# A change to a kernel

A Trainium2 kernel in raw Bass. Each change is traced through the code before it is run; then its result is given, and at the end why.

## The inputs

From the reference program:

~~~python
kernel_name = 'mk_gnn_ffn_d1_gnn_r8_678a8a'
~~~

The reference program's inputs, by name, type and shape:

~~~text
x: float32 [6250, 256]
src: int32 [100000]
dst: int32 [100000]
L0_gnn_w_in: float32 [256, 256]
L0_gnn_b_in: float32 [256]
L0_gnn_ln1_g: float32 [2, 256]
L0_gnn_ln1_b: float32 [2, 256]
L0_gnn_ln2_g: float32 [2, 256]
L0_gnn_ln2_b: float32 [2, 256]
L0_gnn_wq: float32 [2, 256, 256]
L0_gnn_bq: float32 [2, 256]
L0_gnn_wk: float32 [2, 256, 256]
L0_gnn_bk: float32 [2, 256]
L0_gnn_wv: float32 [2, 256, 256]
L0_gnn_bv: float32 [2, 256]
L0_gnn_wo: float32 [2, 256, 256]
L0_gnn_bo: float32 [2, 256]
L0_gnn_w1: float32 [2, 256, 1024]
L0_gnn_b1: float32 [2, 1024]
L0_gnn_w2: float32 [2, 1024, 256]
L0_gnn_b2: float32 [2, 256]
L0_ffn_attention_mask: float32 [8, 1, 1, 512]
L0_ffn_wr: float32 [256, 1]
L0_ffn_br: float32 [1]
L0_ffn_w1: float32 [256, 1024]
L0_ffn_b1: float32 [1024]
L0_ffn_w2: float32 [1024, 256]
L0_ffn_b2: float32 [256]
~~~

## The kernel

This version passes the check below. Parts that the changes do not touch are left out, as marked.

~~~python
from contextlib import ExitStack
import concourse.bass as bass
from concourse import mybir
ALU = mybir.AluOpType
ACT = mybir.ActivationFunctionType
AX = mybir.AxisListType
F32 = mybir.dt.float32
BF16 = mybir.dt.bfloat16
I32 = mybir.dt.int32
P = 128
N, D = 6250, 256
E = 100000
H, DH = 8, 32
FF = 1024
# ... lines 15 to 20 left out
BLOCKS = -(-N // P)
LAST = N - (BLOCKS - 1) * P
G = 8
# ... lines 24 to 26 left out
SC = -(-STEPS // P)
ENDS = 2 * STEPS
ETILES = ENDS // P
assert ENDS % P == 0
MERGES = ETILES + BLOCKS - 1
KV = 2 * D
QC = D + 2 * H
SELW = P + 2
ZM = 40
PAD_DST = 50000
class Phase(ExitStack):
    def __init__(self, nc):
        super().__init__()
        self.nc, self.semaphores = nc, []
# ... lines 41 to 49 left out
class Progress:
    def __init__(self, nc, ctx, name, lanes):
        self.sems = [ctx.semaphore(f"{name}_{i}") for i in range(lanes)]
        self.base = [0] * lanes
        self.steps = ()
    def begin(self, steps):
        self.steps = tuple(steps)
        self.place = {s: i + 1 for i, s in enumerate(self.steps)}
        assert len(self.place) == len(self.steps)
        self.told = [0] * len(self.sems)
    def end(self, turns):
        for i, t in enumerate(turns):
            self.base[i] += t * len(self.steps)
    def at(self, turn, step):
        lane, k, c = turn
        value = self.base[lane] + c * len(self.steps) + self.place[step]
        return value if k is None else k * len(self.steps) + value
    def wait(self, eng, turn, step, beside=None):
        if beside is not None:
            wait_beside(eng, beside, self.sems[turn[0]], self.at(turn, step))
        else:
            eng.wait_ge(self.sems[turn[0]], self.at(turn, step))
    def last_of(self, *steps):
        return max(steps, key=lambda s: self.place[s])
    def wait_turn(self, eng, turn, beside=None):
        lane, k, c = turn
        value = self.base[lane] + c * len(self.steps)
        value = value if k is None else k * len(self.steps) + value
        if beside is not None:
            wait_beside(eng, beside, self.sems[lane], value)
        else:
            eng.wait_ge(self.sems[lane], value)
    def tick(self, ins, turn, step):
        lane = turn[0]
        assert self.steps[self.told[lane] % len(self.steps)] == step, (step, self.steps[self.told[lane] % len(self.steps)])
        self.told[lane] += 1
        ins.then_inc(self.sems[lane], 1)
        return ins
def wait_beside(eng, plain, sem, value):
    if not isinstance(value, int):
        value = eng.to_reg(value)
        eng.wait_ge(plain, 1)
    eng.wait_ge(sem, value)
def bc(ap, shape):
    return ap.broadcast_to(shape)
def plan_steps(nc, src, dst, dram, keep):
    with Phase(nc) as ctx:
        def sb(name, shape, dt=F32):
            return ctx.enter_context(nc.sbuf_tensor("plan_" + name, shape, dt))
        def ps(name, shape, dt=F32):
            return ctx.enter_context(nc.psum_tensor("plan_" + name, shape, dt))
        def sem(name):
            return ctx.semaphore("plan_" + name)
# ... lines 103 to 113 left out
        step = sb("step", [P, SC])
# ... lines 115 to 137 left out
        last = sb("last", [P, SC, P])
# ... lines 139 to 142 left out
        pt = [ps(f"pt{i}", [P, 3, P]) for i in range(2)]
# ... lines 144 to 162 left out
        s_first = sem("first")
# ... lines 164 to 179 left out
        def _(dve):
            def link(ins, name=None):
                ins.then_inc(s_v, 1)
# ... lines 183 to 238 left out
            link(v.tensor_tensor(last[:, :, 0:P - 1], dg[:, :, 0:P - 1], dg[:, :, 1:P], ALU.not_equal), "last")
# ... lines 240 to 242 left out
            for j in range(SC):
                dve.wait_ge(s_turned, j + 1)
                v.tensor_copy(tab_i[:, j * P:(j + 1) * P], pt[j % 2][:, 0, :]).then_inc(s_taken, 1)
                v.tensor_copy(tab_c[:, j * P:(j + 1) * P], pt[j % 2][:, 1, :]).then_inc(s_taken, 1)
                v.tensor_copy(tab_l[:, j * P:(j + 1) * P], pt[j % 2][:, 2, :]).then_inc(s_taken, 1)
# ... lines 248 to 266 left out
        at = count["at"]
        @block.gpsimd
        def _(pool):
# ... lines 270 to 282 left out
            g.indirect_dma_start(eg[:, :], None, dram["ends"][0:ENDS].rearrange("(t p) -> t p", p=P),
                                 bass.IndirectOffsetOnAxis(ap=etile_i[:, 0:1], axis=0)).then_inc(s_egather, 16)
        @block.sync
        def _(sp):
# ... lines 287 to 312 left out
            sp.dma_start(dram["last"], tab_l[:, :]).then_inc(s_store, 16)
# ... lines 314 to 318 left out
        def _(pe):
# ... lines 320 to 323 left out
            pe.wait_ge(s_v, at["last"])
            for j in range(SC):
# ... lines 326 to 329 left out
                t.transpose(pt[j % 2][:, 2, :], last[:, j, :], keep["ident"][:, :]).then_inc(s_turned, 1)
# ... lines 331 to 333 left out
            t.transpose(pe3[:, :], erel[:, :], keep["ident"][:, :]).then_inc(s_eturn, 1)
def constants(nc, keep):
    with Phase(nc) as ctx:
# ... lines 337 to 342 left out
        def _(pool):
            g = nc.gpsimd
            g.memset(keep["ident"][:, :], 0.0).then_inc(s_a, 1)
# ... lines 346 to 354 left out
            nc.vector.tensor_copy(keep["part"][:, :], part_i[:, :])
# ... lines 356 to 359 left out
QBUFS = 2
ABUFS = 4
def later(turn, n):
    lane, k, c = turn
    g = 4 * c + lane + n
    return (g % 4, k, g // 4)
def is_first(turn):
    return turn[1] is None and turn[0] == 0 and turn[2] == 0
def edge_pass(nc, layer, dram, keep):
    with Phase(nc) as ctx:
        def sb(name, shape, dt=F32):
            return ctx.enter_context(nc.sbuf_tensor(f"edge{layer}_{name}", shape, dt))
        def ps(name, shape, dt=F32):
            return ctx.enter_context(nc.psum_tensor(f"edge{layer}_{name}", shape, dt))
        def sem(name):
            return ctx.semaphore(f"edge{layer}_{name}")
        acc, ends, qc = keep["acc"], keep["ends"], keep["qc"]
        kv = sb("kv", [P, 2, G, KV])
# ... lines 378 to 381 left out
        last = sb("last", [P, 4, G])
# ... lines 383 to 400 left out
        s_row = [[sem(f"rows{i}_{j}") for j in range(G)] for i in range(2)]
        dve_p = Progress(nc, ctx, f"edge{layer}_dve", 4)
        act_p = Progress(nc, ctx, f"edge{layer}_act", 4)
        pe_p = Progress(nc, ctx, f"edge{layer}_pe", 4)
        dve_steps = ["spread"]
# ... lines 406 to 413 left out
        def fill(sems, depth, turn):
            lane, k, c = turn
            if depth == 4:
                return sems[lane], (16 * (c + 1) if k is None else k * 16 + 16 * (c + 1))
            n = 2 * c + lane // 2
            return sems[lane % 2], (16 * (n + 1) if k is None else k * 32 + 16 * (n + 1))
# ... lines 420 to 429 left out
        def number(turn, scale):
            lane, k, c = turn
            g = (4 * c + lane) * scale
            return g if k is None else k * (4 * scale) + g
        block = ctx.enter_context(nc.Block())
        @block.sync
        def _(sp):
# ... lines 437 to 443 left out
            def load_rel(turn, wait=True):
                if wait:
                    dve_p.wait(sp, later(turn, -2), "spread", beside=s_clear)
# ... lines 447 to 449 left out
            def load_rest(turn, wait=True):
                if wait:
                    before = later(turn, -4)
                    dve_p.wait(sp, before, f"value{PAIRS - 1}", beside=s_clear)
                    act_p.wait(sp, before, f"ends{G - 1}", beside=s_clear)
                slot = turn[0]
                s = s_table[slot]
                for tab, name in ((col, "col"), (last, "last")):
                    sp.dma_start(tab[:, slot, :], dram[name][:, bass.ds(number(turn, G), G)]).then_inc(s, 16)
# ... lines 459 to 461 left out
            def load_flags(turn, wait=True):
                if wait:
                    dve_p.wait(sp, later(turn, -2), "top", beside=s_clear)
                s = fill(s_flags, 2, turn)[0]
                for w in range(2):
                    rows = dram["flags"][w][bass.ds(number(turn, G), G), :].unsqueeze(1)
                    sp.dma_start(flags[:, turn[0] % 2, w, :], bc(rows, [G, H, P])).then_inc(s, 16)
# ... lines 469 to 493 left out
        def _(pool):
            def rows(turn, first=False):
                lane = turn[0] % 2
                for j in range(G):
                    if j == 0:
                        wait_beside(pool, s_clear, *fill(s_idx, 4, turn))
                    if not first:
                        pe_p.wait(pool, later(turn, -2), f"sums{j}", beside=s_clear)
                    nc.gpsimd.indirect_dma_start(
                        kv[:, lane, j, :], None, dram["kv"],
                        bass.IndirectOffsetOnAxis(ap=idx[:, turn[0], j:j + 1], axis=0)).then_inc(s_row[lane][j], 16)
# ... lines 505 to 512 left out
        def _(dve):
# ... lines 514 to 518 left out
            def spread_of(turn, first=False):
                if not first:
                    pe_p.wait(dve, later(turn, -2), f"q{PAIRS - 1}")
# ... lines 522 to 524 left out
            def table(turn, times=3):
                lane, k, c = turn
                value = 48 * (c + 1)
                dve.wait_ge(s_table[lane], value if k is None else k * 48 + value)
            def body(turn, first=False, end=False):
                before = None if first else later(turn, -1)
                for what, m in WEAVE:
                    lane = turn[0] % 2
                    if what == "product":
                        pe_p.wait(dve, turn, f"q{m}")
# ... lines 535 to 552 left out
            def scan_up(turn):
# ... lines 554 to 556 left out
                dve.wait_ge(s_flags[lane % 2], value if k is None else k * 64 + value)
                pe_p.wait(dve, turn, "score_t")
                dve_p.tick(v.tensor_tensor_scan(up[:, :], flags[:, lane % 2, 0, :], pst, -BIG, ALU.add, ALU.max),
                           turn, "up")
            def rest(turn, what, m, earliest=False):
# ... lines 562 to 566 left out
                elif what == "weigh":
                    table(turn)
                    pe_p.wait(dve, turn, "max_t")
# ... lines 570 to 573 left out
                elif what == "tail":
                    if not earliest:
                        pe_p.wait(dve, later(turn, -1), f"sums{2 * m + 1}")
# ... lines 577 to 580 left out
                    if m == 0:
                        act_p.wait(dve, turn, "weights")
# ... lines 583 to 592 left out
        def _(pe):
            t = nc.tensor
            pe.wait_ge(s_clear, 1 + ABUFS)
            def q_at(turn, m):
                if m == 0:
                    lane, k, c = turn
                    value = 48 * (c + 1)
                    wait_beside(pe, s_clear, s_table[lane], value if k is None else k * 48 + value)
# ... lines 601 to 603 left out
            def spread_q(turn, m, at, first=False):
# ... lines 605 to 608 left out
                elif not first:
                    dve_p.wait(pe, later(turn, -1), f"product{m + PAIRS - QBUFS}")
                for j in (2 * m, 2 * m + 1):
                    mm = t.matmul(psq[m % QBUFS][:, j % 2, :], spread[:, turn[0] % 2, j * P:(j + 1) * P],
                                  qc[:, bass.ds(at[j % 2], D)], start=True, stop=True)
                pe_p.tick(mm, turn, f"q{m}")
            def body(turn, first=False, end=False):
                for what, m in WEAVE:
# ... lines 617 to 625 left out
                    elif what == "turn":
                        dve_p.wait(pe, turn, f"score{PAIRS - 1}", beside=s_clear)
# ... lines 628 to 630 left out
            def rest(turn, what, m, earliest=False):
                lane = turn[0] % 2
                if what == "top":
                    dve_p.wait(pe, turn, "top", beside=s_clear)
                    pe_p.tick(t.transpose(psm, top[:, :], keep["ident"][0:G * H, 0:G * H]), turn, "max_t")
                elif what == "tail":
                    dve_p.wait(pe, turn, f"value{m}")
                    for j in (2 * m, 2 * m + 1):
                        if j >= ABUFS:
                            act_p.wait(pe, turn, f"ends{j - ABUFS}")
                        elif not earliest:
                            act_p.wait(pe, later(turn, -1), f"ends{j + G - ABUFS}")
# ... lines 643 to 656 left out
        def _(act):
# ... lines 658 to 662 left out
            def rest(turn, what, m, places, earliest=False):
                lane = turn[0] % 2
                if what == "top":
                    lane_, k, c = turn
                    value = 48 * (c + 1)
                    wait_beside(act, s_clear, s_table[lane_], value if k is None else k * 48 + value)
# ... lines 669 to 673 left out
                elif what == "tail":
                    if m + 1 < PAIRS:
                        places[m + 1] = columns_at(turn, m + 1)
                    for j in (2 * m, 2 * m + 1):
                        at = places[m][j % 2]
                        if j > 0 or not earliest:
                            act_p.wait(act, turn if j else later(turn, -1), f"acc{(j - 1) % G}")
                        pe_p.wait(act, turn, f"sums{j}")
# ... lines 682 to 694 left out
def merge_ends(nc, layer, dram, keep):
    with Phase(nc) as ctx:
        def sb(name, shape, dt=F32):
            return ctx.enter_context(nc.sbuf_tensor(f"merge{layer}_{name}", shape, dt))
        def ps(name, shape, dt=F32):
            return ctx.enter_context(nc.psum_tensor(f"merge{layer}_{name}", shape, dt))
        def sem(name):
            return ctx.semaphore(f"merge{layer}_{name}")
        ends, qc, ident = keep["ends"], keep["qc"], keep["ident"]
# ... lines 704 to 709 left out
        part = sb("part", [P, 2, QC - D + H])
        rows = sb("rows", [P, ETILES * QC])
        one_hot = sb("one_hot", [P, 2, P])
        eregs = sb("eregs", [1, P, 2], I32)
        pt = [ps(f"t{i}", [P, 512]) for i in range(2)]
# ... lines 715 to 720 left out
        dve_p = Progress(nc, ctx, f"merge{layer}_dvep", 2)
        pe_p = Progress(nc, ctx, f"merge{layer}_pep", 2)
# ... lines 723 to 732 left out
        def number(turn):
            lane, k, c = turn
            return 2 * c + lane if k is None else k * 2 + (2 * c + lane)
# ... lines 736 to 741 left out
        def _(dve):
            v = nc.vector
            def link(ins, name=None):
                ins.then_inc(s_v, 1)
# ... lines 746 to 778 left out
            def body(turn):
                lane = turn[0]
                pe_p.wait_turn(dve, turn)
# ... lines 782 to 785 left out
                pe_p.wait(dve, turn, "summed")
# ... lines 787 to 792 left out
        at = count["at"]
# ... lines 794 to 798 left out
        def _(pe):
# ... lines 800 to 802 left out
            for u in range(ETILES):
# ... lines 804 to 806 left out
                t.transpose(pt[u % 2][:, 0:P], ends[:, 0, cut], ident[:, :])
                t.transpose(pt[u % 2][:, P:D], ends[:, 1, cut], ident[:, :])
                for i, row in enumerate((ends[0:H, 2, cut], closing[:, cut], up[:, cut])):
                    mm = t.transpose(pt[u % 2][:, D + i * H:D + (i + 1) * H], row, ident[0:H, 0:H])
                mm.then_inc(s_turned, 1)
            pe.wait_ge(s_v, at[f"row{ETILES - 1}"])
            pe.wait_ge(s_regs, 16)
            def body(turn):
                lane = turn[0]
                at_ = pe.value_load(eregs[0:1, bass.ds(number(turn), 1), 0:1], min_val=0, max_val=(ETILES - 1) * QC)
                dve_p.wait(pe, turn, "one_hot")
                pe_p.tick(t.matmul(pm[lane][:, :], one_hot[:, lane, :], rows[:, bass.ds(at_, QC)],
                                   start=True, stop=True), turn, "summed")
            pairs_of(pe, body)
# ... lines 821 to 838 stand in the diff
        def sb(name, shape, dt=F32):
            return ctx.enter_context(nc.sbuf_tensor(f"{kind}_{name}", shape, dt))
        def ps(name, shape, dt=F32):
            return ctx.enter_context(nc.psum_tensor(f"{kind}_{name}", shape, dt))
        def sem(name):
            return ctx.semaphore(f"{kind}_{name}")
        acc, qc, ident, self_ = keep["acc"], keep["qc"], keep["ident"], keep["self"]
        x = sb("x", [P, 2, D])
        h = sb("h", [P, 2, D])
        xn = sb("xn", [P, 2, D])
        xt = sb("xt", [P, 2, D])
        st = sb("st", [P, 2, 6])
        mv = sb("mv", [P, 2, 2])
        var = sb("var", [P, 2, 1])
        minus_half = sb("minus_half", [P, 2, 1])
        half_bits = sb("half_bits", [P, 2, 1], I32)
        yy = sb("yy", [P, 2, 1])
# ... lines 856 to 861 stand in the diff
            n = vec.shape[0] // P
            t = sb(name, [P, n])
            loads.append((t[:, :], vec.rearrange("(c p) -> p c", p=P)))
            return t
        def row_of(name, vec, into=None):
            n = vec.shape[0]
            t = sb(name, [P, n]) if into is None else into
            loads.append((t[:, 0:n] if into is None else into, vec.partition_broadcast(P)))
            return t
        def mat_of(name, mat, into=None):
            c = mat.shape[0] // P
            t = sb(name, [P, c, mat.shape[1]])[:, :, :] if into is None else into
# ... lines 874 to 878 left out
        if kind != "last":
# ... lines 880 to 886 left out
            kv_out = sb("kv_out", [P, 2, KV])
        if kind != "first":
# ... lines 889 to 892 left out
            w_2 = mat_of("w_2", a["L0_gnn_w2"][layer])
# ... lines 894 to 898 left out
            ab = sb("ab", [P, 2, 3, P])
            agg = sb("agg", [P, 2, D])
            zm = sb("zm", [P, 2, 2 * H])
# ... lines 902 to 906 left out
            z2 = sb("z2", [P, 2, H])
            has = sb("has", [P, 2, H])
            hid = sb("hid", [P, 2, FF])
        if kind == "last":
            f_1 = mat_of("f_1", a["L0_ffn_w1"])
            f_b1 = col_of("f_b1", a["L0_ffn_b1"])
            f_2 = mat_of("f_2", a["L0_ffn_w2"])
            f_b2 = row_of("f_b2", a["L0_ffn_b2"])
# ... lines 915 to 920 stand in the diff
        s_h = [sem(f"h{i}") for i in range(2)]
        s_v = [sem(f"v{i}") for i in range(2)]
        s_hout = [sem(f"h_out{i}") for i in range(2)]
        s_kvout = [sem(f"kv_out{i}") for i in range(2)]
        def norm_steps(tag):
            return [f"{tag}_{s}" for s in
                    ["stats", "moments", "var", "minus_half", "bits", "guess"] +
                    [f"{x}{n}" for n in range(NEWTON) for x in ("square", "newton")] + ["normed"]]
        dve_steps = {
            "norm_in": norm_steps("in"), "project_in": ["h"], "norm_q": norm_steps("q"),
            "qkv_out": ["kv", "q", "qk", "self"],
            "sums_in": ["h_b", "agg", "zm", "top", "has", "below_m", "below_s"],
            "merge": ["z_scaled", "e_has", "z_sum", "z_inv", "by", "agg_scaled", "v_scaled", "merged"],
            "attended": ["attended"],
            "norm_ff": norm_steps("ff") + ["h_b2"] + (["h_x"] if kind == "last" else []),
            "ffn_out": ["ffn"], "norm_out": norm_steps("out"),
# ... lines 937 to 977 stand in the diff
            b = (2 * c + lane) * scale
            return b if k is None else k * (2 * scale) + b
        def landed(eng, sems, turn, beside=None):
            lane, k, c = turn
            value = 16 * (c + 1) if k is None else k * 16 + 16 * (c + 1)
            if beside is None:
                eng.wait_ge(sems[lane], value)
            else:
                wait_beside(eng, beside, sems[lane], value)
        def stored_before(eng, sems, turn):
            lane, k, c = turn
            if k is not None or c > 0:
                eng.wait_ge(sems[lane], 16 * c if k is None else k * 16 + 16 * c)
        block = ctx.enter_context(nc.Block())
        @block.sync
        def _(sp):
            def load(turn, first=False, rows=P):
                lane = turn[0]
                before = later(turn, -2)
                at = bass.ds(number(turn, P), rows)
                full = bass.ds(number(turn, P), P)
                if kind != "middle":
                    if not first:
                        dve_p.wait(sp, before, "in_normed" if kind == "first" else "h_x", beside=s_zero)
                    sp.dma_start(x[0:rows, lane, :], a["x"][at, :]).then_inc(s_x[lane], 16)
                if kind != "first":
                    if not first:
# ... lines 1005 to 1032 stand in the diff
                    landed(sp, s, (0, None, BLOCKS // 2))
                    landed(sp, s, (1, None, BLOCKS // 2 - 1))
        @block.gpsimd
        def _(pool):
            with nc.allow_non_contiguous_dma(reason="biases and gains as columns"):
                for tile_, source in loads:
                    pool.dma_start(tile_, source).then_inc(s_weights, 16)
        @block.vector
        def _(dve):
            v = nc.vector
            def step(ins, turn, name):
                dve_p.tick(ins, turn, name)
                dve_p.wait(dve, turn, name)
            def norm(turn, rows, tag):
                i = turn[0]
                dve_p.tick(v.bn_stats(out=st[:, i, :], in_=rows), turn, f"{tag}_stats")
                dve_p.wait(dve, turn, f"{tag}_stats", beside=s_weights)
# ... lines 1050 to 1057 left out
                for n in range(NEWTON):
                    step(v.scalar_tensor_tensor(out=yy[:, i, :], in0=rs[:, i, :], scalar=minus_half[:, i, 0:1],
                                                in1=rs[:, i, :], op0=ALU.mult, op1=ALU.mult),
                         turn, f"{tag}_square{n}")
                    step(v.scalar_tensor_tensor(out=rs[:, i, :], in0=yy[:, i, :], scalar=1.5, in1=rs[:, i, :],
                                                op0=ALU.add, op1=ALU.mult), turn, f"{tag}_newton{n}")
                step(v.tensor_scalar(xn[:, i, :], rows, mv[:, i, 0:1], rs[:, i, 0:1], ALU.subtract, ALU.mult),
                     turn, f"{tag}_normed")
            def heads(ap):
                return ap.rearrange("p (h d) -> p h d", h=H)
            def per_head(ap):
                return bc(ap.unsqueeze(2), [P, H, DH])
            def do(turn, stage):
                i = turn[0]
# ... lines 1072 to 1077 stand in the diff
                    pe_p.wait(dve, turn, "in_p")
                    step(v.tensor_tensor(hi, prod, b_in[:, :], ALU.add), turn, "h")
                elif stage == "norm_q":
                    norm(turn, hi, "q")
                elif stage == "qkv_out":
                    pe_p.wait(dve, turn, "qkv")
                    stored_before(dve, s_kvout, turn)
                    q = qc[:, bass.ds(number(turn, QC), D)]
                    dve_p.tick(v.tensor_tensor(kv_out[:, i, :], ph[i][:, D:3 * D], b_qkv[:, D:3 * D], ALU.add),
                               turn, "kv")
                    step(v.tensor_tensor(q, ph[i][:, 0:D], b_qkv[:, 0:D], ALU.add), turn, "q")
                    dve_p.tick(v.tensor_tensor(tmp[:, i, :], q, kv_out[:, i, 0:D], ALU.mult), turn, "qk")
                    dve_p.wait(dve, turn, "qk", beside=s_weights)
                    step(v.tensor_reduce(self_[:, bass.ds(number(turn, H), H)], heads(tmp[:, i, :]), AX.X, ALU.add),
                         turn, "self")
                elif stage == "sums_in":
                    landed(dve, s_h, turn)
                    if kind == "middle":
                        stored_before(dve, s_hout, turn)
                    dve_p.tick(v.tensor_tensor(hi, h_in[:, i, :], b_o[:, :], ALU.add), turn, "h_b")
                    pe_p.wait(dve, turn, "acc_t")
# ... lines 1099 to 1108 stand in the diff
                    step(v.tensor_scalar(has[:, i, :], z, 0.5, None, ALU.is_ge), turn, "has")
                    dve_p.tick(v.tensor_tensor(dd[:, i, 0:H], m, mx[:, i, :], ALU.subtract), turn, "below_m")
                    dve_p.tick(v.tensor_tensor(dd[:, i, H:2 * H], own, mx[:, i, :], ALU.subtract), turn, "below_s")
                elif stage == "merge":
                    def both(ap):
                        return ap.rearrange("p (c h) -> p c h", c=2)
                    z, m = zm[:, i, 0:H], zm[:, i, H:2 * H]
                    act_p.wait(dve, turn, "exp")
                    dve_p.tick(v.tensor_tensor(zz[:, i, :], z, ee[:, i, 0:H], ALU.mult), turn, "z_scaled")
                    step(v.tensor_tensor(both(eh[:, i, :]), both(ee[:, i, :]), bc(has[:, i, :].unsqueeze(1), [P, 2, H]),
                                         ALU.mult), turn, "e_has")
                    step(v.tensor_tensor(z2[:, i, :], zz[:, i, :], ee[:, i, H:2 * H], ALU.add), turn, "z_sum")
                    step(v.reciprocal(zz[:, i, :], z2[:, i, :]), turn, "z_inv")
                    step(v.tensor_tensor(both(zm[:, i, :]), both(eh[:, i, :]), bc(zz[:, i, :].unsqueeze(1), [P, 2, H]),
# ... lines 1123 to 1129 left out
                elif stage == "attended":
                    pe_p.wait(dve, turn, "attend")
                    step(v.tensor_tensor(hi, hi, prod, ALU.add), turn, "attended")
                elif stage == "norm_ff":
                    norm(turn, hi, "ff")
                    step(v.tensor_tensor(hi, hi, b_2[:, :], ALU.add), turn, "h_b2")
                    if kind == "last":
                        landed(dve, s_x, turn)
                        dve_p.tick(v.tensor_tensor(hi, hi, xi, ALU.add), turn, "h_x")
                elif stage == "ffn_out":
                    pe_p.wait(dve, turn, "ffn_2")
                    if kind == "last":
                        dve_p.wait(dve, turn, "h_x")
                        step(v.tensor_tensor(tmp[:, i, :], hi, prod, ALU.add), turn, "ffn")
                    else:
                        step(v.tensor_tensor(hi, hi, prod, ALU.add), turn, "ffn")
# ... lines 1146 to 1164 stand in the diff
            blocks_of(dve, do)
        @block.tensor
        def _(pe):
            t = nc.tensor
            def turn_rows(turn, rows, name):
                for half in range(2):
                    mm = t.transpose(pt[turn[0]][:, half * P:(half + 1) * P], rows[:, half * P:(half + 1) * P],
                                     ident[:, :])
                pe_p.tick(mm, turn, name)
            def project(turn, w, name):
                for half in range(2):
                    mm = t.matmul(pt[turn[0]][:, D:2 * D], xt[:, turn[0], half * P:(half + 1) * P], w[:, half, :],
                                  start=(half == 0), stop=(half == 1))
                pe_p.tick(mm, turn, name)
            def hidden(turn, w, name):
                i = turn[0]
                for c in range(FF // P):
                    for half in range(2):
                        mm = t.matmul(ph[i][:, c * P:(c + 1) * P], w[:, half, c * P:(c + 1) * P],
# ... lines 1184 to 1194 stand in the diff
                i = turn[0]
                if stage in ("norm_in", "norm_q", "norm_ff", "norm_out"):
# ... lines 1197 to 1203 stand in the diff
                    act_p.wait(pe, turn, "q_x")
                    for at, n in ((0, 512), (512, D)):
                        for half in range(2):
# ... lines 1207 to 1218 stand in the diff
                elif stage == "attend":
                    act_p.wait(pe, turn, "agg_x")
                    project(turn, w_o, "attend")
                elif stage == "ffn_1":
# ... lines 1223 to 1234 stand in the diff
        def _(act):
            s = nc.scalar
            def do(turn, stage):
                i = turn[0]
                if stage in ("norm_in", "norm_out", "turn_agg"):
                    tag = {"norm_in": "in", "norm_out": "out", "turn_agg": "agg"}[stage]
                    pe_p.wait(act, turn, f"{tag}_t")
                    act_p.tick(s.copy(xt[:, i, :], pt[i][:, 0:D]), turn, f"{tag}_x")
                elif stage in ("norm_q", "norm_ff"):
                    tag, g, b = ("q", g1, b1n) if stage == "norm_q" else ("ff", g2, b2n)
                    pe_p.wait(act, turn, f"{tag}_t")
                    for half in range(2):
                        cut = slice(half * P, (half + 1) * P)
# ... lines 1248 to 1256 stand in the diff
                    name, func, bias = (("gelu", ACT.Gelu, b_1) if stage == "ffn_1" else
                                        ("gelu_out", ACT.Gelu_apprx_tanh, f_b1))
                    for c in range(FF // P):
                        if c % BANK == 0:
                            pe_p.wait(act, turn, f"{stage}_{c // BANK}")
                        cut = slice(c * P, (c + 1) * P)
                        act_p.tick(s.activation(hid[:, i, cut], ph[i][:, cut], func, bias=bias[:, c:c + 1]),
                                   turn, f"{name}{c}")
            act.wait_ge(s_weights, 16 * len(loads))
            blocks_of(act, do)
def select_and_store(nc, dram, keep, out):
    with Phase(nc) as ctx:
        def sb(name, shape, dt=F32):
            return ctx.enter_context(nc.sbuf_tensor(f"final_{name}", shape, dt))
        def sem(name):
            return ctx.semaphore(f"final_{name}")
        acc, qc, gates = keep["acc"], keep["qc"], keep["gates"]
# ... lines 1274 to 1279 left out
        part = sb("part", [P, 1])
        ones = sb("ones", [P, P])
        before = sb("before", [P, P])
# ... lines 1283 to 1295 left out
        rows = sb("rows", [P, 7, D])
# ... lines 1297 to 1299 left out
        prior = ctx.enter_context(nc.psum_tensor("final_prior", [P, BLOCKS], F32))
# ... lines 1301 to 1304 left out
        s_prior = sem("prior")
# ... lines 1306 to 1308 left out
        SPAN = 7
# ... lines 1310 to 1320 left out
        def _(dve):
            v = nc.vector
            def link(ins, name=None):
                ins.then_inc(s_v, 1)
# ... lines 1325 to 1380 left out
        at = count["at"]
        @block.tensor
        def _(pe):
            t = nc.tensor
            for i, n in enumerate(need):
# ... lines 1386 to 1391 left out
                t.matmul(total[:, :], ones[:, :], part[:, :], start=True, stop=True).then_inc(s_total, 1)
        @block.sync
        def _(sp):
            for n in range(BLOCKS // SPAN):
                sp.wait_ge(s_v, at[f"rows{n}"])
                r = rows if n % 2 == 0 else rows2
                first = n * SPAN * P
# ... lines 1399 to 1401 left out
                else:
# ... lines 1403 to 1405 left out
                    sp.dma_start(out[first + whole:N, :], r[0:LAST, SPAN - 1, :]).then_inc(s_out[n % 2], 16)
            sp.wait_ge(s_out[0], 16 * 5)
            sp.wait_ge(s_out[1], 16 * 3)
def build(nc, a, out):
    with ExitStack() as ctx:
        def sb(name, shape, dt=F32):
            return ctx.enter_context(nc.sbuf_tensor(name, shape, dt))
        def dr(name, shape, dt=F32):
            return nc.dram_tensor(name, shape, dt).ap()
        keep = {"ident": sb("ident", [P, P]), "cols": sb("cols", [P, SELW]), "part": sb("part", [P, 1]),
                "ecol": sb("ecol", [P, P]), "self": sb("self", [P, BLOCKS * H]), "gates": sb("gates", [P, BLOCKS])}
        dram = {"src": dr("src_padded", (TILES * P,), I32), "dst": dr("dst_padded", (TILES * P,), I32),
                "ends": dr("step_ends", (SC * P * 2,)), "regs": dr("step_regs", (SC * P, 2), I32),
                "rel": dr("step_rel", (SC * P, P), BF16), "flags": dr("step_flags", (2, SC * P, P)),
                "idx": dr("step_src", (P, SC * P), I32), "col": dr("step_col", (P, SC * P)),
                "last": dr("step_last", (P, SC * P)), "eregs": dr("end_regs", (P, 2), I32),
                "h": dr("h", (BLOCKS * P, D)), "kv": dr("kv", (BLOCKS * P, KV))}
        constants(nc, keep)
        plan_steps(nc, a["src"], a["dst"], dram, keep)
        keep["qc"] = sb("qc", [P, BLOCKS * QC])
        keep["acc"] = sb("acc", [P, 3, (BLOCKS + 1) * P])
        clear_sums(nc, keep)
        node_pass(nc, "first", a, dram, keep)
        for layer in range(LAYERS):
            with nc.sbuf_tensor(f"ends{layer}", [P, 3, ENDS], F32) as ends:
# ... lines 1431 to 1455 left out
~~~

## The check

Each version is built for the chip and then run in the instruction-level simulator with its race detector on. The run must end, and the outputs must be finite and agree with the reference within bounds. A version can fail by a data race, a semaphore race, a deadlock, NaN or inf, wrong values, a read of memory that it has not written, or a refusal by the build. The simulator fills memory that was never written with NaN and refuses most reads of bytes that still belong to an earlier tile. The race detector takes semaphore waits and drains, with what follows from them, as order. Queue order serves between TensorE's matmuls and transposes, except in the row-tile case below; on another engine it does not order a compute instruction's write after an earlier compute instruction's read, whatever the distance. It also counts as data races, when nothing orders them, two engines on one PSUM bank and 32-partition quadrant, reads included; two matmuls from different row tiles of one tiling mode into one bank and quadrant; and two Pool instructions in which different Q7 cores both read or both write the same 16 partitions, the cores being counted from each operand's start partition. A wait on an engine's compute instruction covers its earlier compute instructions. Most reads of SBUF or PSUM bytes last written under another tensor's name are refused, padding included.

## Change 1, to the kernel above

~~~diff
--- before.py
+++ after.py
@@ -821,18 +821,32 @@
 RSQRT_GUESS = 0x5F3759DF
 NEWTON = 3
 BANK = 4
+ROLES = {"next": 1, "new": 0, "old": -1, "older": -2}
 WEAVES = {
-    "first": (("old", "norm_q"), ("old", "qkv"), ("new", "norm_in"), ("old", "qkv_out"), ("new", "project_in")),
-    "middle": (("new", "sums_in"), ("old", "ffn_2"), ("new", "merge"), ("old", "ffn_out"), ("new", "turn_agg"),
-               ("new", "attend"), ("old", "norm_q"), ("new", "attended"), ("old", "qkv"), ("new", "norm_ff"),
-               ("new", "ffn_1"), ("old", "qkv_out")),
-    "last": (("new", "sums_in"), ("old", "ffn_2"), ("new", "merge"), ("old", "ffn_out"), ("new", "turn_agg"),
-             ("new", "attend"), ("old", "norm_out"), ("new", "attended"), ("old", "out_1"), ("new", "norm_ff"),
-             ("old", "gate"), ("old", "out_2"), ("old", "y_out"), ("new", "ffn_1")),
+    "first": (("older", "qkv"), ("new", "norm_in"), ("new", "project"), ("older", "qkv_out"),
+              ("old", "project_in"), ("old", "norm_q")),
+    "middle": (("new", "sums_in"), ("new", "merge"), ("older", "qkv"), ("older", "qkv_out"), ("new", "turn_agg"),
+               ("new", "attend"), ("old", "ffn_2"), ("new", "attended"), ("new", "norm_ff"), ("next", "sums_t"),
+               ("new", "ffn_1"), ("old", "ffn_out"), ("old", "norm_q")),
+    "last": (("new", "sums_in"), ("new", "merge"), ("older", "out_1"), ("older", "gate"), ("new", "turn_agg"),
+             ("new", "attend"), ("older", "out_2"), ("old", "ffn_2"), ("new", "attended"), ("new", "norm_ff"),
+             ("older", "y_out"), ("next", "sums_t"), ("new", "ffn_1"), ("old", "ffn_out"), ("old", "norm_out")),
 }
+class RoleProgress:
+    def __init__(self, nc, ctx, name, weave, steps):
+        self.of = {}
+        for role in ROLES:
+            mine = [s for which, stage in weave if which == role for s in steps.get(stage, ())]
+            if mine:
+                progress = Progress(nc, ctx, f"{name}_{role}", 2)
+                progress.begin(mine)
+                self.of.update({s: progress for s in mine})
+    def wait(self, eng, turn, step, beside=None):
+        self.of[step].wait(eng, turn, step, beside)
+    def tick(self, ins, turn, step):
+        return self.of[step].tick(ins, turn, step)
 def node_pass(nc, kind, a, dram, keep):
     weave = WEAVES[kind]
-    stages = [stage for part in ("new", "old") for which, stage in weave if which == part]
     layer = 0 if kind != "last" else 1
     nxt = 0 if kind == "first" else 1
     with Phase(nc) as ctx:
@@ -856,6 +870,7 @@
         rs = sb("rs", [P, 2, 1])
         tmp = sb("tmp", [P, 2, D])
         pt = [ps(f"pt{i}", [P, 512]) for i in range(2)]
+        sums = [ps(f"sums{i}", [P, 512]) for i in range(2)]
         ph = [ps(f"ph{i}", [P, 1024]) for i in range(2)]
         loads = []
         def col_of(name, vec):
@@ -915,6 +930,7 @@
             w_r = row_of("w_r", a["L0_ffn_wr"].rearrange("d o -> (d o)"))
             b_r = row_of("b_r", a["L0_ffn_br"])
             gate = sb("gate", [P, 2, 1])
+            scratch = sb("scratch", [P, D])
         s_weights = sem("weights")
         s_zero = sem("zero")
         s_x = [sem(f"x{i}") for i in range(2)]
@@ -937,41 +953,38 @@
             "gate": ["weighed", "base", "gate0", "gate", "gate_kept"], "y_out": ["y_b", "y"],
         }
         pe_steps = {
-            "norm_in": ["in_t"], "project_in": ["in_p"], "norm_q": ["q_t"], "qkv": ["qkv"],
-            "sums_in": ["acc_t"], "turn_agg": ["agg_t"], "attend": ["attend"], "norm_ff": ["ff_t"],
+            "norm_in": ["in_t"], "project": ["in_p"], "norm_q": ["q_t"], "qkv": ["qkv"],
+            "sums_t": ["acc_t"], "turn_agg": ["agg_t"], "attend": ["attend"], "norm_ff": ["ff_t"],
             "ffn_1": ["ffn_1_0", "ffn_1_1"], "ffn_2": ["ffn_2"],
             "norm_out": ["out_t"], "out_1": ["out_1_0", "out_1_1"], "out_2": ["out_2"],
         }
         act_steps = {
             "norm_in": ["in_x"], "norm_q": ["q_x0", "q_x"],
-            "sums_in": ["acc", "exp"], "turn_agg": ["agg_x"], "norm_ff": ["ff_x0", "ff_x"],
+            "sums_t": ["acc"], "sums_in": ["exp"], "turn_agg": ["agg_x"], "norm_ff": ["ff_x0", "ff_x"],
             "ffn_1": [f"gelu{i}" for i in range(FF // P)], "norm_out": ["out_x"],
             "out_1": [f"gelu_out{i}" for i in range(FF // P)],
         }
-        progress = {}
-        for name, steps in (("dve", dve_steps), ("pe", pe_steps), ("act", act_steps)):
-            progress[name] = Progress(nc, ctx, f"{kind}_{name}", 2)
-            progress[name].begin([s for stage in stages for s in steps.get(stage, ())])
-        dve_p, pe_p, act_p = progress["dve"], progress["pe"], progress["act"]
+        dve_p = RoleProgress(nc, ctx, f"{kind}_dve", weave, dve_steps)
+        pe_p = RoleProgress(nc, ctx, f"{kind}_pe", weave, pe_steps)
+        act_p = RoleProgress(nc, ctx, f"{kind}_act", weave, act_steps)
         def later(turn, n):
             lane, k, c = turn
             b = 2 * c + lane + n
             return (b % 2, k, b // 2)
-        def woven(do, new, old):
-            for which, stage in weave:
-                turn = new if which == "new" else old
-                if turn is not None:
-                    do(turn, stage)
+        def exists(turn):
+            return turn[1] is not None or 0 <= 2 * turn[2] + turn[0] < BLOCKS
+        def woven(do, turn):
+            for role, stage in weave:
+                if exists(later(turn, ROLES[role])):
+                    do(later(turn, ROLES[role]), stage)
         def blocks_of(eng, do):
-            woven(do, (0, None, 0), None)
-            for b in range(1, 4):
-                woven(do, later((0, None, 0), b), later((0, None, 0), b - 1))
+            for b in range(-1, 4):
+                woven(do, later((0, None, 0), b))
             with eng.Fori(2, BLOCKS // 2) as k:
                 for lane in range(2):
-                    woven(do, (lane, k, 0), later((lane, k, 0), -1))
-            final = (0, None, BLOCKS // 2)
-            woven(do, final, later(final, -1))
-            woven(do, None, final)
+                    woven(do, (lane, k, 0))
+            for b in range(BLOCKS - 1, BLOCKS + 2):
+                woven(do, later((0, None, 0), b))
         assert BLOCKS % 2 == 1
         def number(turn, scale=1):
             lane, k, c = turn
@@ -1005,28 +1018,30 @@
                         dve_p.wait(sp, before, "merged", beside=s_zero)
                     sp.dma_start(h_in[:, lane, :], dram["h"][full, :]).then_inc(s_h[lane], 16)
                     sp.dma_start(v_in[:, lane, :], dram["kv"][full, D:KV]).then_inc(s_v[lane], 16)
-            def store(turn):
+            def store_h(turn):
                 lane = turn[0]
-                at = bass.ds(number(turn, P), P)
-                if kind == "last":
-                    return
                 dve_p.wait(sp, turn, "h" if kind == "first" else "ffn", beside=s_zero)
-                sp.dma_start(dram["h"][at, :], h[:, lane, :]).then_inc(s_hout[lane], 16)
+                sp.dma_start(dram["h"][bass.ds(number(turn, P), P), :], h[:, lane, :]).then_inc(s_hout[lane], 16)
+            def store_kv(turn):
+                lane = turn[0]
                 dve_p.wait(sp, turn, "kv", beside=s_zero)
-                sp.dma_start(dram["kv"][at, :], kv_out[:, lane, :]).then_inc(s_kvout[lane], 16)
+                sp.dma_start(dram["kv"][bass.ds(number(turn, P), P), :], kv_out[:, lane, :])\
+                    .then_inc(s_kvout[lane], 16)
             def one(turn, b=None):
-                if b is None or b + 1 < BLOCKS:
-                    load(later(turn, 1), first=b == 0, rows=LAST if b == BLOCKS - 2 else P)
-                if b is None or b > 0:
-                    store(later(turn, -1))
+                if exists(later(turn, 1)):
+                    load(later(turn, 1), first=b is not None and b < 1, rows=LAST if b == BLOCKS - 2 else P)
+                if kind != "last":
+                    if exists(later(turn, -1)):
+                        store_h(later(turn, -1))
+                    if exists(later(turn, -2)):
+                        store_kv(later(turn, -2))
             sp.wait_ge(s_zero, 1)
-            load((0, None, 0), first=True)
-            for b in range(4):
+            for b in range(-1, 4):
                 one(later((0, None, 0), b), b)
             with sp.Fori(2, BLOCKS // 2 - 1) as k:
                 for lane in range(2):
                     one((lane, k, 0))
-            for b in range(BLOCKS - 3, BLOCKS + 1):
+            for b in range(BLOCKS - 3, BLOCKS + 2):
                 one(later((0, None, 0), b), b)
             if kind != "last":
                 for s in (s_hout, s_kvout):
@@ -1072,6 +1087,8 @@
                 xi, hi, prod = x[:, i, :], h[:, i, :], pt[i][:, D:2 * D]
                 if stage == "norm_in":
                     landed(dve, s_x, turn)
+                    if exists(later(turn, -2)):
+                        pe_p.wait(dve, later(turn, -2), "q_t")
                     norm(turn, xi, "in")
                 elif stage == "project_in":
                     stored_before(dve, s_hout, turn)
@@ -1099,10 +1116,10 @@
                     z, m = zm[:, i, 0:H], zm[:, i, H:2 * H]
                     own = self_[:, bass.ds(number(turn, H), H)]
                     at = number(turn, QC)
-                    dve_p.tick(v.tensor_tensor(agg[:, i, :], pt[i][:, 0:D], qc[:, bass.ds(at, D)], ALU.add),
+                    dve_p.tick(v.tensor_tensor(agg[:, i, :], sums[i][:, 0:D], qc[:, bass.ds(at, D)], ALU.add),
                                turn, "agg")
                     step(v.tensor_tensor(zm[:, i, :].rearrange("p (c h) -> p c h", c=2),
-                                         pt[i][:, D:D + 64].rearrange("p (c n) -> p c n", c=2)[:, :, 0:H],
+                                         sums[i][:, D:D + 64].rearrange("p (c n) -> p c n", c=2)[:, :, 0:H],
                                          qc[:, bass.ds(at + D, 2 * H)].rearrange("p (c h) -> p c h", c=2), ALU.add),
                          turn, "zm")
                     dve_p.tick(v.tensor_tensor(mx[:, i, :], own, m, ALU.max), turn, "top")
@@ -1146,19 +1163,19 @@
                 elif stage == "norm_out":
                     norm(turn, tmp[:, i, :], "out")
                 elif stage == "gate":
-                    dve_p.tick(v.tensor_tensor(agg[:, i, :], xn[:, i, :], w_r[:, :], ALU.mult), turn, "weighed")
+                    dve_p.tick(v.tensor_tensor(scratch[:, :], xn[:, i, :], w_r[:, :], ALU.mult), turn, "weighed")
                     dve_p.tick(v.tensor_tensor(qc[:, bass.ds(number(turn, QC), D)], tmp[:, i, :], xn[:, i, :],
                                                ALU.add), turn, "base")
                     dve_p.wait(dve, turn, "weighed")
-                    step(v.tensor_reduce(gate[:, i, :], agg[:, i, :], AX.X, ALU.add), turn, "gate0")
+                    step(v.tensor_reduce(gate[:, i, :], scratch[:, :], AX.X, ALU.add), turn, "gate0")
                     step(v.tensor_tensor(gate[:, i, :], gate[:, i, :], b_r[:, :], ALU.add), turn, "gate")
                     dve_p.tick(v.tensor_copy(keep["gates"][:, bass.ds(number(turn), 1)], gate[:, i, :]),
                                turn, "gate_kept")
                 elif stage == "y_out":
                     pe_p.wait(dve, turn, "out_2")
-                    step(v.tensor_tensor(agg[:, i, :], prod, f_b2[:, :], ALU.add), turn, "y_b")
+                    step(v.tensor_tensor(scratch[:, :], sums[i][:, 0:D], f_b2[:, :], ALU.add), turn, "y_b")
                     step(v.tensor_scalar(acc[:, 0:2, bass.ds(number(turn, P), P)],
-                                         agg[:, i, :].rearrange("p (c n) -> p c n", c=2), gate[:, i, 0:1], None,
+                                         scratch[:, :].rearrange("p (c n) -> p c n", c=2), gate[:, i, 0:1], None,
                                          ALU.mult), turn, "y")
             v.memset(x[:, :, :], 0.0).then_inc(s_zero, 1)
             dve.wait_ge(s_weights, 16 * len(loads))
@@ -1184,11 +1201,10 @@
                                       xt[:, i, half * P:(half + 1) * P], start=(half == 0), stop=(half == 1))
                     if c % BANK == BANK - 1:
                         pe_p.tick(mm, turn, f"{name}_{c // BANK}")
-            def output(turn, w, name, gelu):
-                i = turn[0]
+            def output(turn, w, name, gelu, out):
                 for c in range(FF // P):
                     act_p.wait(pe, turn, f"{gelu}{c}")
-                    mm = t.matmul(pt[i][:, D:2 * D], hid[:, i, c * P:(c + 1) * P], w[:, c, :],
+                    mm = t.matmul(out, hid[:, turn[0], c * P:(c + 1) * P], w[:, c, :],
                                   start=(c == 0), stop=(c == FF // P - 1))
                 pe_p.tick(mm, turn, name)
             def do(turn, stage):
@@ -1197,7 +1213,7 @@
                     tag = stage[5:]
                     dve_p.wait(pe, turn, f"{tag}_normed")
                     turn_rows(turn, xn[:, i, :], f"{tag}_t")
-                elif stage == "project_in":
+                elif stage == "project":
                     act_p.wait(pe, turn, "in_x")
                     project(turn, w_in, "in_p")
                 elif stage == "qkv":
@@ -1207,12 +1223,15 @@
                             mm = t.matmul(ph[i][:, at:at + n], xt[:, i, half * P:(half + 1) * P],
                                           w_qkv[:, half, at:at + n], start=(half == 0), stop=(half == 1))
                     pe_p.tick(mm, turn, "qkv")
-                elif stage == "sums_in":
+                elif stage == "sums_t":
                     act_p.wait(pe, turn, "acc", beside=s_weights)
-                    dve_p.wait_turn(pe, turn, beside=s_weights)
+                    if exists(later(turn, -2)):
+                        dve_p.wait(pe, later(turn, -2), "zm", beside=s_weights)
+                    if kind == "last" and exists(later(turn, -4)):
+                        dve_p.wait(pe, later(turn, -4), "y_b", beside=s_weights)
                     for half in range(2):
-                        t.transpose(pt[i][:, half * P:(half + 1) * P], ab[:, i, half, :], ident[:, :])
-                    pe_p.tick(t.transpose(pt[i][:, D:D + ZM], ab[0:ZM, i, 2, :], ident[0:ZM, 0:ZM]), turn, "acc_t")
+                        t.transpose(sums[i][:, half * P:(half + 1) * P], ab[:, i, half, :], ident[:, :])
+                    pe_p.tick(t.transpose(sums[i][:, D:D + ZM], ab[0:ZM, i, 2, :], ident[0:ZM, 0:ZM]), turn, "acc_t")
                 elif stage == "turn_agg":
                     dve_p.wait(pe, turn, "merged")
                     turn_rows(turn, agg[:, i, :], "agg_t")
@@ -1223,12 +1242,14 @@
                     act_p.wait(pe, turn, "ff_x")
                     hidden(turn, w_1, "ffn_1")
                 elif stage == "ffn_2":
-                    output(turn, w_2, "ffn_2", "gelu")
+                    output(turn, w_2, "ffn_2", "gelu", pt[i][:, D:2 * D])
                 elif stage == "out_1":
                     act_p.wait(pe, turn, "out_x")
                     hidden(turn, f_1, "out_1")
                 elif stage == "out_2":
-                    output(turn, f_2, "out_2", "gelu_out")
+                    if exists(later(turn, 2)):
+                        dve_p.wait(pe, later(turn, 2), "zm")
+                    output(turn, f_2, "out_2", "gelu_out", sums[i][:, 0:D])
             pe.wait_ge(s_weights, 16 * len(loads))
             blocks_of(pe, do)
         @block.scalar
@@ -1248,9 +1269,11 @@
                         act_p.tick(s.activation(xt[:, i, cut], pt[i][:, cut], ACT.Identity,
                                                 bias=b[:, half:half + 1], scale=g[:, half:half + 1]),
                                    turn, f"{tag}_x" if half else f"{tag}_x0")
+                elif stage == "sums_t":
+                    if exists(later(turn, -2)):
+                        pe_p.wait(act, later(turn, -2), "acc_t")
+                    act_p.tick(s.copy(ab[:, i, :, :], acc[:, :, bass.ds(number(turn, P), P)]), turn, "acc")
                 elif stage == "sums_in":
-                    pe_p.wait_turn(act, turn)
-                    act_p.tick(s.copy(ab[:, i, :, :], acc[:, :, bass.ds(number(turn, P), P)]), turn, "acc")
                     dve_p.wait(act, turn, "below_s")
                     act_p.tick(s.activation(ee[:, i, :], dd[:, i, :], ACT.Exp, scale=SCALE), turn, "exp")
                 elif stage in ("ffn_1", "out_1"):
~~~

### Trace

1. Hunks in order.
 - `ROLES` and the new `WEAVES` set four block offsets (+1, 0, -1, -2). `RoleProgress` makes one two-lane `Progress` per role. `stages` goes.
 - `sums` adds two `[P, 512]` PSUM tensors. `scratch` adds 1 KiB of SBUF in kind "last".
 - Step tables: "project" splits from "project_in", and "sums_t" splits from "sums_in". `exists`, `woven` and `blocks_of` are rewritten.
 - SP: `store` becomes `store_h` and `store_kv`, with new trip ranges.
 - DVE: `norm_in` gains a wait on `q_t`. `agg` and `zm` read `sums[i]`. Gate and y use `scratch`. `y_b` reads `sums[i]`.
 - PE: `output` takes its destination. `sums_t` writes `sums[i]` behind waits on `zm` and `y_b`. `out_2` writes `sums[i]` behind `zm` two blocks on.
 - ACT: the copy of `acc` to `ab` moves to `sums_t`, behind `acc_t` of t-2.

2. Space. PSUM holds `pt` 2 banks, `sums` 2, and `ph` 2 x 4 KiB = 4 banks. That is 8 of the 8 that the Trainium skill's PSUM page gives. In SBUF for "last", `acc` takes 76800 bytes and `qc` 49 x 272 x 4 = 53312. The visible node buffers take about 66 KiB, `scratch` included. The sum is near 196 KiB against about 208, with some small tensors unseen. At most 24 progress semaphores per phase are few.

3. Trips. N = 6250 gives BLOCKS = 49. The prologue runs b = -1..3, the loop k = 2..23 covers b = 4..47, and the epilogue runs 48, 49, 50. "next" does block 0 at b = -1 and block 48 at b = 47. At b = 48, block 49 fails `exists`. "older" does block 0 at b = 2 and block 48 at b = 50. Every role covers 0..48 once. For `later((0,None,0), -1)`, b = -1 gives (1, None, -1), so `2 * -1 + 1` is -1 and nothing runs on it but "next". In the loop, t-4 of "next" is b-3, which is at least 1.

4. Semaphore values. Does a role's count survive the split? `self.of[step]` always picks the Progress whose role ticks that step. A turn ticks its whole list in weave order. DVE "older" in "last" is `weighed, base, gate0, gate, gate_kept, y_b, y`, and the code ticks in that order. ACT "new" is `exp, agg_x, ff_x0, ff_x, gelu0..7`. For k = 2, lane 0, c = -2, the value is 2*len - 2*len + place, which is block 0. No printed line still calls `wait_turn` on a `RoleProgress`.

5. SP. The prologue loads 0..4, k = 2..22 loads 5..46, and the tail b = 46..50 loads 47 and then 48 with `LAST` rows at b = 47. `first` is true for blocks 0 and 1 only. `store_h` reaches 48 at b = 49, and `store_kv` reaches 48 at b = 50. The final `landed` totals of 25 and 24 per lane match. Could SP block DVE? `load(b+1)` precedes the wait for `ffn`(b-1), which DVE meets at the end of trip b without needing SP further. `sums_in`(b) needs store_h(b-2), issued in one(b-1). `qkv_out`(b-2) needs store_kv(b-4), issued in one(b-2). No cycle.

6. Kind "first". PE runs qkv(b-2), in_t(b), in_p(b), q_t(b-1). Does `in_normed`(b) overwrite `xn[i]` under q_t(b-2)? The new `pe_p.wait(dve, later(turn, -2), "q_t")` closes it. Does in_t hit `pt[i]` under ACT's q_x(b-2) read? PE's qkv(b-2) waited for `q_x` first. `xt[i]` is rewritten by in_x(b), which waits for in_t(b), behind qkv(b-2) on PE. The h(b) read of `pt[i]` is a trip later, and the next PE write there, q_t(b), waits for `q_normed`. `ph[i]` is rewritten by qkv(b) after q_x(b), which follows q_normed(b), which DVE issues after qkv_out(b-2).

7. Kind "middle", banks of `pt`. In trip b, agg_t(b) and attend(b) use `pt[i]`, and ffn_2(b-1) uses `pt[1-i]`. Before agg_t(b), the last reader of `pt[i]` was q_x(b-2), awaited by qkv(b-2) earlier in the same PE trip. Before ffn_2(b-1), the readers were attended(b-1) and ff_x(b-1). The first is covered by ff_t(b-1) waiting for `ff_normed`, the second by ffn_1(b-1) waiting for `ff_x`. For `ph[i]`, ffn_1(b) follows ff_normed(b), which comes after qkv_out(b-2) on DVE. qkv(b-2) follows ffn_2(b-2), which awaited every gelu.

8. The `sums` banks. In "last", at trip b: agg and zm(b) read `sums[b%2]`, out_2(b-2) then writes that bank, y_b(b-2) reads it, and acc_t(b+2) writes it in trip b+1.
 - zm before out_2: `dve_p.wait(pe, later(turn, 2), "zm")`. The wait also covers the earlier `agg`.
 - y_b(b-2) before acc_t(b+2): `later(turn, -4)` with `"y_b"`.
 - End case: out_2(47) at b = 49 has no block 49 to wait for, and y_b(45) read `sums[1]` at b = 47. out_2(47) waits for gelu_out(47), which goes back through out_x and out_t to out_normed(47) at b = 48, after y_b(45) on DVE. out_2(48) against y_b(46) has the same chain one trip later.
 
 Only written columns are read: D..D+7 and D+32..D+39 out of `D:D+ZM`.

9. Kind "last", SBUF. `hid[i]`: gelu_out(b-2) writes after out_1_0(b-2), behind ffn_2(b-2) on PE. gelu(b) writes after ffn_1_0(b), behind out_2(b-2). `ph[i]` follows the same waits. `scratch` is one buffer, but every reader (`gate0`, `y`) is a `step`, which waits on itself before the next write. `base` reads `xn[i]` without a step, and the later `gate0` wait covers it before norm_ff(b) writes. `acc` is written at block b-2 while ACT reads b+1, and the read of b-2 was awaited through acc_t.

10. Now `tmp[i]` and `xn[i]` of block b-2 must live from trip b-1 across merge(b) to gate(b-2). Does merge write either? The lines for `by` to `merged` are left out. The load of `v_in` waits for "merged", not "v_scaled", which fits a product kept in `v_in`. That is not proof, and no printed merge line touches `tmp` or `xn`. The same concern for `agg` is met by `scratch`.

11. Deadlock in "last". PE order is out_1(b-2), agg_t(b), attend(b), out_2(b-2), ffn_2(b-1), ff_t(b), acc_t(b+1), ffn_1(b), out_t(b-1). ACT order is exp(b), gelu_out(b-2), agg_x, ff_x, acc(b+1), gelu(b), out_x(b-1). DVE order is sums_in, merge, gate(b-2), attended, norm_ff, y_out(b-2), ffn_out(b-1), norm_out(b-1). Each wait points to an item earlier in these lists or in a former trip. acc_t(b+1) needs zm(b-1) and y_b(b-3), both from former trips.

12. `ab[i]`: the ACT copy for t waits for acc_t(t-2), and PE waits for `acc`. `dd` and `ee` keep the exp and below_s pair.

13. Weighing. No printed line leaves an access unordered, and counts, banks and ends agree. The riskiest new access is out_2 sharing `sums[i]` with acc_t, closed by the `zm` and `y_b` waits and by the out_normed chain at the end. The remaining doubt is the hidden merge lines, which could give wrong values. The forecast is a pass.

Verdict before the run: it passes the check (chance of passing: 80 in 100).

### Result

The version passed the check.

## Why change 1 passed

A near version failed with a data race:

~~~text
RaceCondition: Single-core race (core 0)
WRITE(first_xn) without proper synchronization with prior op READ(first_xn) which is PE instruction #34, but this WRITE is only synchronized with PE instructions through #29.
Prior Instruction I-1145 :  PE Matmult wait:S[first_dve_old_0]>=14 out=[dt.float32@first_pt0_set:[[512, 128], [1, 128]]] in=[dt.float32@ident_set:[[128, 128], [1, 128]], dt.float32@first_xn_set:[[512, 128], [1, 128]]] start_tensor_calc=True stop_tensor_calc=True is_transpose=True tile_size=(128, 128) tile_position=(0, 0) 
[cut]
~~~

From that version to this one:

~~~diff
--- before.py
+++ after.py
@@ -1088,4 +1088,6 @@
                 if stage == "norm_in":
                     landed(dve, s_x, turn)
+                    if exists(later(turn, -2)):
+                        pe_p.wait(dve, later(turn, -2), "q_t")
                     norm(turn, xi, "in")
                 elif stage == "project_in":
~~~

The weak place is `xn[i]` in kind "first". The new weave has PE issue q_t(b-1) after in_p(b), and DVE issue `norm_in`(b) before `qkv_out`(b-2). When DVE reaches in_normed(2), its last wait on PE is the one for `in_p` of block 0, made in trip 1. Nothing else orders the write of `xn[:, 0, :]` after q_t(0) has read it. The added `pe_p.wait(dve, later(turn, -2), "q_t")` does so, and `exists` skips it for blocks 0 and 1.

The near version lacks those two lines. Its message names a WRITE of `first_xn` against a PE transpose that reads `first_xn_set` into `first_pt0_set` and waits for `first_dve_old_0` >= 14. Role "old" has `h` plus 13 norm steps, so 14 is q_normed of block 0 and the reader is q_t(0). "Through #29" against #34 fits: after in_p(0) come two transposes and two matmuls of block 1, then q_t(0). The message does not print the writer; in_normed(2) is likely.

The old weave protected this because `qkv_out`(b-2) waited for `qkv` one trip before `norm_in`(b).

The rule comes from the check: a write needs a wait that covers the earlier read on another engine.

On a chip. No chip run of this version is shown, and a pass in the simulator leaves that open.

The trace in hindsight. The forecast was right. Step 6 decided it: it asked whether `in_normed`(b) overwrites `xn[i]` under q_t(b-2) and quoted the wait that the near run shows to be needed. The trip, store and semaphore counts recount correctly: 25 and 24 stores per lane, all roles over blocks 0 to 48, eight PSUM banks. Step 13 ranked out_2 on `sums[i]` as riskiest; no run shown tests removing its waits (not run). Step 10 rested on left-out merge lines, and step 2's sum on some unseen buffers; the pass settles both for the simulator.

To carry over. When a software pipeline is deepened and stages move, list each double-buffered tile's last reader on another engine, and check that the writer's last wait on that engine, in the new issue order, still covers that read.
